# A change to a kernel

A Trainium2 kernel in raw Bass. Each change is traced through the code before it is run; then its result is given, and at the end why.

## The inputs

From the reference program:

~~~python
kernel_name = 'mk_dlrm_tower_d1_rec_r8_456d15'
~~~

The reference program's inputs, by name, type and shape:

~~~text
dense_ctx: float32 [2048, 16]
ids: int32 [2048, 39]
tbl_0: float32 [1000, 16]
tbl_1: float32 [1000, 16]
tbl_2: float32 [12500, 16]
tbl_3: float32 [1000, 16]
tbl_4: float32 [12500, 16]
tbl_5: float32 [1250, 16]
tbl_6: float32 [1000, 16]
tbl_7: float32 [12500, 16]
tbl_8: float32 [1000, 16]
tbl_9: float32 [125000, 16]
tbl_10: float32 [125000, 16]
tbl_11: float32 [12500, 16]
tbl_12: float32 [12500, 16]
tbl_13: float32 [125000, 16]
tbl_14: float32 [125000, 16]
tbl_15: float32 [125000, 16]
tbl_16: float32 [1250, 16]
tbl_17: float32 [1000, 16]
tbl_18: float32 [12500, 16]
tbl_19: float32 [12500, 16]
tbl_20: float32 [1000, 16]
tbl_21: float32 [1250, 16]
tbl_22: float32 [125000, 16]
tbl_23: float32 [1250, 16]
tbl_24: float32 [1250, 16]
tbl_25: float32 [12500, 16]
tbl_26: float32 [1000, 16]
tbl_27: float32 [125000, 16]
tbl_28: float32 [125000, 16]
tbl_29: float32 [1000, 16]
tbl_30: float32 [125000, 16]
tbl_31: float32 [125000, 16]
tbl_32: float32 [1250, 16]
tbl_33: float32 [1250, 16]
tbl_34: float32 [1000, 16]
tbl_35: float32 [125000, 16]
tbl_36: float32 [1000, 16]
tbl_37: float32 [125000, 16]
tbl_38: float32 [1000, 16]
W_top1: float32 [208, 512]
b_top1: float32 [512]
W_top2: float32 [512, 256]
b_top2: float32 [256]
W_top3: float32 [256, 1]
L0_rec_W0: float32 [128, 1521]
L0_rec_b0: float32 [128]
L0_rec_W1: float32 [128, 2496]
L0_rec_b1: float32 [128]
~~~

## The kernel

This version passes the check below. Parts that the changes do not touch are left out, as marked.

~~~python
from collections import namedtuple
from contextlib import ExitStack
import concourse.bass as bass
import numpy as np
from concourse import mybir
F32 = mybir.dt.float32
F32R = mybir.dt.float32r
I32 = mybir.dt.int32
ALU = mybir.AluOpType
ACT = mybir.ActivationFunctionType
AX_X = mybir.AxisListType.X
P = 128
B, F, D = 2048, 39, 16
H1, OUT = 64, 128
TILES = B // P
HALVES = 2
DH = D // HALVES
COLS = P * DH
BANK = 512
NBANK = COLS // BANK
GROUPS = 3
P0 = GROUPS * F
SHIFT_BASE_STEP = [(0, 1), (3, 1), (6, 1), (0, 0), (17, 0)]
NX = len(SHIFT_BASE_STEP)
X_ORDER = (3, 0, 1, 2, 4)
LEFT = (NX, NX)
LEFT_PARTS = [(h, q) for h in range(HALVES) for q in range(NBANK)]
LEFT_ROWS = P // len(LEFT_PARTS)
LEFT_BASE, LEFT_APART = 18, 4
SPARE, SPARE_STEP = 10, 2
SPARE_FROM = {0: 19, 1: 20, 2: 21, 3: 0, 4: 1}
ROWS0 = P0 + SPARE
LANDED = 16 * 2
LEFT_LANDED = 16 * 2 * len(LEFT_PARTS)
XROWS = max([b + s * (GROUPS - 1) + F for b, s in SHIFT_BASE_STEP] + [LEFT_ROWS - 2 + LEFT_BASE + LEFT_APART + 1]
            + [f + SPARE_STEP * (SPARE - 1) + 1 for f in SPARE_FROM.values()])
XD = F * D
PIECES = -(-XD // P)
LAST_PIECE = XD - (PIECES - 1) * P
AGAIN = -(-(XROWS - F) * D // P)
assert 0 < AGAIN < PIECES
X_WRITES = 3
HOT_ROWS = 125
HOT = ((1000, 4), (1000, 4), (1000, 4), (1250, 4), (1250, 3))
SIDE = 4
HOT_CHUNKS = [v // HOT_ROWS for v, _ in HOT]
HOT_SIDES = [sides for _, sides in HOT]
HOT_FIELDS = sum(HOT_SIDES)
HOT_AT = [sum(HOT_SIDES[:m]) for m in range(len(HOT))]
HOT_TABLE_AT = [sum(c * n * D for c, n in zip(HOT_CHUNKS[:m], HOT_SIDES)) for m in range(len(HOT))]
HOT_TABLES = sum(c * n * D for c, n in zip(HOT_CHUNKS, HOT_SIDES))
HOT_COUNTS = sorted(set(HOT_CHUNKS))
HOT_COUNT_AT = {c: sum(HOT_COUNTS[:n]) for n, c in enumerate(HOT_COUNTS)}
HOT_TABLE_PARTS = (slice(0, HOT_TABLE_AT[3]), slice(HOT_TABLE_AT[3], HOT_TABLES))
HOT_BATCHES = ((0, 3), (3, 5))
POOLED = F - HOT_FIELDS
FIRST_PIECES = -(-POOLED * D // P)
FIRST_LAST = POOLED * D - (FIRST_PIECES - 1) * P
POOLED_AGAIN = min(XROWS - F, POOLED) * D
HOT_AGAIN = max(0, -(-(XROWS - F - POOLED) // SIDE))
assert all(v == HOT_ROWS * c for (v, _), c in zip(HOT, HOT_CHUNKS)) and HOT_AGAIN <= HOT_BATCHES[0][1]
def field_order(sizes):
    hot = []
    for v, sides in HOT:
        hot += [f for f in range(F) if sizes[f] == v and f not in hot][:sides]
    return [f for f in range(F) if f not in hot] + hot
RY, RX, UY, VX = 4, 5, 16, 8
# ... lines 68 to 71 left out
MOST = 3
S_FREE = ((1, 0, 2), NBANK * 4), ((4, 3), NBANK * 8)
def steps_of(units, split_at):
    return [(units[n - 1] if n - 1 in split_at else None, unit)
            for n, unit in enumerate(units) if n not in split_at]
STEPS0 = [steps_of(units, SPLIT_AT0) for units in UNITS0]
STEPS1 = steps_of(UNITS1, SPLIT_AT1)
def parts(unit):
    return (tuple(range(NBANK)),) if len(unit) * NBANK <= MOST else tuple((q,) for q in range(NBANK))
def granules(steps):
    return [(unit, banks, split) for first, second in steps for unit, split in ((first, True), (second, False))
            if unit is not None for banks in parts(unit)]
REDUCE_AT = 1
FIRST_HOOK = 0
AHEAD = NBANK
NUNIT = 6
SPLIT_BANKS = 9
SPLIT_AT = (0, 3, 6, 0, 3, 5, 7, 3)
WT1_USED, FEAT_USED = 4, 1
HID1, HID2 = 512, 256
M1, M2 = HID1 // P, HID2 // P
QB = B // BANK
TILES_PER_Q = TILES // QB
EMBS, IDS = 2, 3
SMALL = {"hot_counts": sum(HOT_COUNTS), "b0": 1, "b1": 1, "bt1": M1, "bt2": M2, "wt3": M2}
SMALL_AT = {name: sum(list(SMALL.values())[:n]) for n, name in enumerate(SMALL)}
Count = namedtuple("Count", "units plains splits")
def size(steps):
    formed = granules(steps)
    splits = sum(split for _, _, split in formed)
    return Count(len(formed), len(formed) - splits, splits)
def kinds(steps):
    return [split for _, _, split in granules(steps)]
def plus(*counts):
    return Count(*(sum(column) for column in zip(*counts)))
def split_granules(steps):
    return [(n + 1, unit) for n, (unit, _, split) in enumerate(granules(steps)) if split]
def shares_banks(order):
    unit = [unit for _, unit in split_granules(STEPS1)]
    held = [set(range(at, at + len(one))) for at, one in zip(SPLIT_AT, unit)]
    return max((n for n in range(order) if held[n] & held[order]), default=None)
C0, C1 = size(STEPS0[0]), size(STEPS1)
assert size(STEPS0[1]) == C0
PROLOGUE = Count(0, 0, 0)
L0_ODD = C0
L1_EVEN = plus(C0, C0)
L0_EVEN = L1_LAST = plus(C0, C0, C1)
L1_ODD = plus(C0, C0, C1, C0)
FIRST_L1, FIRST_L0_ODD = C0, plus(C0, C1)
PER_TILE = plus(C0, C0, C1, C1)
assert PER_TILE.units % NUNIT == 0 and C0.splits == 0 and C1.splits == len(SPLIT_AT)
ALL = plus(*[PER_TILE] * TILES)
def before(i, turn):
    return Count(*(i * per + at for per, at in zip(PER_TILE, turn)))
def products_of(steps, split):
    return sorted(pair for step in steps for pair in (step[0] if split else step[1]) or ())
PLAIN0 = products_of(STEPS0[0], False)
PLAIN1, SPLIT1 = products_of(STEPS1, False), products_of(STEPS1, True)
def interaction_kernel(nc, *, dense_t, ids, hot_ids, hot_tables, small, tables, w0_plain, w1_plain, w1_split,
                       wt1, wt2, ident, out):
    with ExitStack() as ctx:
        def sb(name, shape, dt=F32):
            return ctx.enter_context(nc.sbuf_tensor(name, shape, dt))
        def ps(name, shape):
            return ctx.enter_context(nc.psum_tensor(name, shape, F32))
        def sem(name):
            return ctx.enter_context(nc.semaphore(name))
        x_dram = nc.dram_tensor("x_rows", [TILES, XD + AGAIN * P, P], F32, kind="ExternalOutput").ap()
        ident_sb = sb("ident_sb", [P, P])
        ids_ring = sb("ids_ring", [P, IDS, F], I32)
        emb = [sb(f"emb{n}", [P, XD]) for n in range(EMBS)]
        x_stage = sb("x_stage", [P, PIECES, P])
        head_tiles = sb("x_tiles", [P, NX, COLS])
        x_tiles = head_tiles[0:P0]
        x_rows0 = head_tiles[0:ROWS0]
        left_tiles = sb("left_tiles", [P, 2, BANK])
        s_tiles = sb("s_tiles", [P, RX, COLS])
        t_tiles = sb("t_tiles", [P, HALVES, RY, COLS])
        unit_ring = sb("unit_ring", [P, NUNIT, MOST, BANK])
        high_ring = sb("high_ring", [P, SPLIT_BANKS, BANK], F32R)
        low_ring = sb("low_ring", [P, SPLIT_BANKS, BANK], F32R)
        hidden = sb("hidden", [H1, COLS])
        direct0 = sb("direct0", [P, COLS])
        direct1 = sb("direct1", [P, HALVES, COLS])
        w0_sb = sb("w0_sb", [P, len(PLAIN0), OUT])
        w1_sb = sb("w1_sb", [P, len(PLAIN1), OUT])
        w1_high = sb("w1_high", [P, len(SPLIT1), OUT], F32R)
        w1_low = sb("w1_low", [P, len(SPLIT1), OUT], F32R)
        small_sb = sb("small_sb", [P, sum(SMALL.values())])
# ... lines 161 to 173 left out
        ones_sb = t_tiles[0:1, 1].rearrange("p j c -> p (j c)")[:, HOT_FIELDS * P:HOT_FIELDS * P + HOT_ROWS]
        s_room, x_room = (tiles[0:HOT_ROWS].rearrange("p k c -> p (k c)") for tiles in (s_tiles, head_tiles))
        unit_room = units_flat[0:HOT_ROWS, 4 * BANK:]
        one_hot = [part[:, 0:n * c * P].rearrange("p (g c b) -> p g c b", g=n, b=P)
# ... lines 178 to 233 left out
        second_x = [sem(f"second_x{j}") for j in range(NX)]
        s_loaded = [sem(f"s_loaded{k}") for k in range(RX)]
        t_loaded = [[sem(f"t_loaded{h}_{j}") for j in range(RY)] for h in range(HALVES)]
        units_formed = sem("units_formed")
        highs_formed = sem("highs_formed")
        lows_formed = sem("lows_formed")
        plains_used = sem("plains_used")
# ... lines 241 to 265 left out
        CONSTS_LANDED = 16 * len(consts)
        HOT_WRITTEN = 16 * (len(HOT_BATCHES) * SIDE + (SIDE if HOT_AGAIN > 0 else 0) + 1)
        block = ctx.enter_context(nc.Block())
        def x_view(i, h, j):
            base, step = SHIFT_BASE_STEP[j]
            rows = x_dram[i]
            return bass.AP(rows.tensor, rows.offset + base * (D * P) + h * COLS,
                           [[D * P, F], [step * D * P, GROUPS], [1, COLS]])
        def spare_view(i, h, j):
            rows = x_dram[i]
            return bass.AP(rows.tensor, rows.offset + SPARE_FROM[j] * (D * P) + h * COLS,
                           [[SPARE_STEP * D * P, SPARE], [1, COLS]])
        def left_view(i, h, side, q):
            rows = x_dram[i]
            at = rows.offset + h * COLS + q * BANK
            if side == 0:
                return bass.AP(rows.tensor, at, [[D * P, LEFT_ROWS], [1, BANK]])
            return bass.AP(rows.tensor, at + LEFT_BASE * (D * P),
                           [[2 * D * P, LEFT_ROWS // 2], [LEFT_APART * D * P, 2], [1, BANK]])
        def left_rows(n):
            return slice(n * LEFT_ROWS, (n + 1) * LEFT_ROWS)
        def s_view(i, h, k):
            rows = x_dram[i]
            return bass.AP(rows.tensor, rows.offset + k * (D * P) + h * COLS,
                           [[0, UY], [RX * D * P, VX], [1, COLS]])
        def t_view(j):
            return hidden[j:H1:RY, :].unsqueeze(1).broadcast_to([UY, VX, COLS])
        @block.sync
        def _(sp):
# ... lines 295 to 301 left out
            def write_x(i):
                def to(line, count, lines=P):
                    return x_dram[i, line:line + (count - 1) * P + lines].rearrange("(t p) b -> p t b", p=lines)
                whole, again = to(0, PIECES - 1), to(XD, AGAIN)
                last = to((PIECES - 1) * P, 1, LAST_PIECE)
                sp.wait_ge(x_staged, i + 1)
                sp.dma_start(whole, x_stage[:, 0:PIECES - 1, :]).then_inc(x_written, 16)
                sp.dma_start(last, x_stage[0:LAST_PIECE, PIECES - 1:PIECES, :]).then_inc(x_written, 16)
                sp.dma_start(again, x_stage[:, 0:AGAIN, :]).then_inc(x_written, 16)
            def load_x(i, h, last_use):
                written = i * (16 * X_WRITES) + 16 * X_WRITES
                views = [x_view(i, h, j) for j in range(NX)]
                spares = [spare_view(i, h, j) for j in range(NX)]
                lefts = [(n, side, left_view(i, part, side, q)) for n, (part, q) in enumerate(LEFT_PARTS)
                         for side in range(2)] if h == 0 else []
                sp.wait_ge(units_formed, last_use)
                sp.wait_ge(x_written, written)
                for j in X_ORDER:
                    sp.dma_start(x_tiles[:, j, :], views[j]).then_inc(x_loaded[j], 16)
                    sp.dma_start(head_tiles[P0:ROWS0, j, :], spares[j]).then_inc(x_loaded[j], 16)
                for n, side, view in lefts:
                    sp.dma_start(left_tiles[left_rows(n), side, :], view).then_inc(left_loaded, 16)
            def write_first_x():
                def to(line, count, lines=P):
                    return x_dram[0, line:line + (count - 1) * P + lines].rearrange("(t p) b -> p t b", p=lines)
                whole = FIRST_PIECES - 1
                sp.wait_ge(x_staged, 1)
                sp.dma_start(to(0, whole), x_stage[:, 0:whole, :]).then_inc(x_written, 16)
                sp.dma_start(to(whole * P, 1, FIRST_LAST), x_stage[0:FIRST_LAST, whole:whole + 1, :])\
                    .then_inc(x_written, 16)
                sp.wait_ge(x_written, 16 * X_WRITES)
                sp.wait_ge(hot_written, HOT_WRITTEN)
            def load_first_x():
                for j in X_ORDER:
                    sp.dma_start(x_tiles[:, j, :], x_view(0, 0, j)).then_inc(x_loaded[j], 16)
            def load_second_x():
                for j in X_ORDER:
                    tile = spare_right if j == NX - 1 else spare_head[:, j, :]
                    sp.dma_start(tile[0:P0, :], x_view(0, 1, j)).then_inc(second_x[j], 16)
                    sp.dma_start(tile[P0:ROWS0, :], spare_view(0, 1, j)).then_inc(second_x[j], 16)
            def load_s(i, h, done=None, turn=None):
                views = [s_view(i, h, k) for k in range(RX)]
                for ks, formed in S_FREE:
                    if turn is not None:
                        sp.wait_ge(units_formed, before(done, turn).units + formed)
                    for k in ks:
                        sp.dma_start(s_tiles[:, k, :], views[k]).then_inc(s_loaded[k], 16)
            def load_second_s(ks, formed):
                sp.wait_ge(units_formed, FIRST_L1.units + formed)
                for k in ks:
                    sp.dma_start(s_tiles[:, k, :], s_view(0, 1, k)).then_inc(s_loaded[k], 16)
            def load_t(i, h):
                sp.wait_ge(hidden_ready, 2 * i + h + 1)
                for j in range(RY):
                    sp.dma_start(t_tiles[:, h, j, :], t_view(j)).then_inc(t_loaded[h][j], 16)
            write_first_x()
            load_first_x()
            sp.wait_ge(x_loaded[X_ORDER[3]], LANDED)
            load_s(0, 0)
            load_t(0, 0)
            sp.wait_ge(feat_zeroed, 1)
            load_second_x()
            sp.dma_start(feat_b[0:D, :], dense_t).then_inc(dense_in, 16)
            write_x(1)
            load_x(1, 0, FIRST_L1.units)
            load_second_s(*S_FREE[0])
            load_t(0, 1)
            load_second_s(*S_FREE[1])
            load_x(1, 1, L1_ODD.units)
            load_t(1, 0)
            load_s(1, 0, 0, L1_ODD)
            write_x(2)
            def tile(i):
                load_x(i + 1, 0, before(i, L1_EVEN).units)
                load_t(i, 1)
                load_s(i, 1, i, L1_EVEN)
                load_x(i + 1, 1, before(i, L1_ODD).units)
                load_t(i + 1, 0)
                load_s(i + 1, 0, i, L1_ODD)
            tile(1)
            with sp.Fori(2, TILES - 1) as i:
                write_x(i + 1)
                tile(i)
            i = TILES - 1
            load_t(i, 1)
            load_s(i, 1, i, L1_EVEN)
            sp.wait_ge(units_formed, before(TILES - 1, L1_EVEN).units)
            sp.dma_start(wt1_sb, wt1).then_inc(head_weights_in, 16)
            sp.dma_start(wt2_sb, wt2).then_inc(head_weights_in, 16)
            sp.wait_ge(y_ready, 1)
            sp.dma_start(out.rearrange("(q b) o -> q (b o)", q=QB), y_sb).then_inc(y_out, 16)
            sp.wait_ge(y_out, 16)
        @block.gpsimd
        def _(pool):
            def gather(i):
                pool.sem_inc(gather_begun, 1)
                for f in range(F if i > 0 else POOLED):
                    nc.gpsimd.indirect_dma_start(
                        out=emb[i % EMBS][:, f * D:(f + 1) * D], out_offset=None, in_=tables[f],
                        in_offset=bass.IndirectOffsetOnAxis(ap=ids_ring[:, i % IDS, f:f + 1], axis=0),
                    ).then_inc(gathered[i % EMBS], 16)
            pool.wait_ge(first_ids_in, 16)
            for i in range(TILES):
                if i >= EMBS:
                    pool.wait_ge(x_transposed, i - EMBS + 1)
                if i > 0:
                    pool.wait_ge(ids_in, i * 16)
# ... lines 409 to 412 left out
        def _(pe):
            def transpose_x(rows):
                pe.sem_inc(transpose_begun, 1)
                for t in range(PIECES):
                    lines = P if t < PIECES - 1 else LAST_PIECE
                    last = nc.tensor.transpose(ps_x[0:lines, t * P:(t + 1) * P], rows[:, t * P:t * P + lines],
                                               ident_sb[:])
                last.then_inc(x_transposed, 1)
            def transpose_first(rows):
                pe.sem_inc(transpose_begun, 1)
                pe.wait_ge(hot_formed, HOT_AT[2])
                for t in range(FIRST_PIECES):
                    lines = P if t < FIRST_PIECES - 1 else FIRST_LAST
                    last = nc.tensor.transpose(ps_x[0:lines, t * P:(t + 1) * P], rows[:, t * P:t * P + lines],
                                               ident_sb[:])
                last.then_inc(x_transposed, 1)
            def spread_ids():
                pe.wait_ge(ones_ready, 1)
                for m, sides in enumerate(HOT_SIDES):
                    if m in (0, 2):
                        pe.wait_ge(hot_row_ready, m // 2 + 1)
                    nc.tensor.matmul(hot_numbers[m], ones_sb, hot_row[:, HOT_AT[m] * P:(HOT_AT[m] + sides) * P],
                                     start=True, stop=True).then_inc(hot_spread, 1)
            def take_hot():
                for m, (chunks, sides) in enumerate(zip(HOT_CHUNKS, HOT_SIDES)):
# ... lines 438 to 449 left out
                    mm.then_inc(hot_taken, 1)
            def keep_busy(count):
                for _ in range(count):
                    nc.tensor.matmul(ps_1[:, 0:BANK], ident_sb[:], w1_sb[:, 0:BANK // OUT, :], start=True, stop=True)
            def left_part(slot):
                weights = w0_sb[:, PLAIN0.index(LEFT), :]
                for n, (h, q) in enumerate(LEFT_PARTS):
                    rows = left_rows(n)
                    mm = nc.tensor.matmul(ps_0[h][:, q * BANK:(q + 1) * BANK], weights[rows], unit_ring[rows, slot, 0, :],
                                          start=(h == 1), stop=(h == 0))
                mm.then_inc(plains_used, 1)
            def plain(acc, granule, weights, order, slot, rows, first, last):
                unit, banks, _ = granule
                if unit == [LEFT]:
                    left_part(slot)
                    return
                for n, pair in enumerate(unit):
                    for at, q in enumerate(banks):
                        mm = nc.tensor.matmul(acc[:, q * BANK:(q + 1) * BANK], weights[0:rows, order.index(pair), :],
                                              unit_ring[0:rows, slot, n * len(banks) + at, :],
                                              start=(first and n == 0), stop=(last and n == len(unit) - 1))
                mm.then_inc(plains_used, 1)
            def split(acc, granule, high, low, order, at, last):
                unit, (q,), _ = granule
                for n, pair in enumerate(unit):
                    passes = ((high, high_ring), (low, high_ring), (high, low_ring))
                    for m, (weights, ring) in enumerate(passes):
                        mm = nc.tensor.matmul(acc[:, q * BANK:(q + 1) * BANK], weights[:, order.index(pair), :],
                                              ring[:, at + n, :], start=False,
                                              stop=(last and n == len(unit) - 1 and m == 2))
                mm.then_inc(splits_used, 1)
            def layer(acc, steps, rows, weights, orders, done, turn, split_first=False, hook=None, hook_at=0, begun_before=False):
                whole, high, low = weights
                splits = formed = 0
                for step, (split_unit, plain_unit) in enumerate(steps):
                    end = step == len(steps) - 1
# ... lines 486 to 489 left out
                    def plain_part(n, last):
                        pe.wait_ge(units_formed, done.units + (formed + n + 1))
                        plain(acc, part[n], whole, orders[0], (turn.units + formed + n) % NUNIT, rows,
                              step == 0 and not begun_before, last)
                    def split_part(n, last):
                        pe.wait_ge(lows_formed, done.splits + (begun + n + 1))
                        split(acc, part[n], high, low, orders[1], SPLIT_AT[begun + n], last)
                    if not of_split:
                        for n in of_plain:
                            plain_part(n, end)
                    elif end and split_first:
                        for n in of_split:
                            split_part(n, False)
                        for n in of_plain:
                            plain_part(n, True)
                    else:
                        for n, m in zip(of_plain, of_split):
                            plain_part(n, False)
                            split_part(m, end)
                    formed += len(part)
                    splits += len(of_split)
                    if step == hook_at and hook is not None:
                        hook()
            def layer0(i, turn, h, evacuated=None):
                def right_half_free():
                    if evacuated is not None:
                        pe.wait_ge(l0_evacuated, evacuated)
                layer(ps_0[h], STEPS0[h], ROWS0, (w0_sb, None, None), (PLAIN0, None), before(i, turn), turn,
                      hook=right_half_free if h == 0 else None, hook_at=len(STEPS0[h]) - 2, begun_before=(h == 1))
            def layer1(i, turn, split_first=False, hook=None, hook_at=0):
                layer(ps_1, STEPS1, P, (w1_sb, w1_high, w1_low), (PLAIN1, SPLIT1), before(i, turn), turn,
                      split_first, hook, hook_at)
            spread_ids()
            take_hot()
            pe.wait_ge(consts_in, CONSTS_LANDED)
            pe.wait_ge(gathered[0], 16 * POOLED)
            transpose_first(emb[0])
            pe.wait_ge(weights_summed, 1)
            pe.wait_ge(weights_split, 1)
            def as_x_arrives():
                for j in X_ORDER[:3]:
                    pe.wait_ge(x_loaded[j], LANDED)
                    keep_busy(2)
            as_x_arrives()
            layer0(0, PROLOGUE, 0)
            keep_busy(4)
            pe.wait_ge(t_loaded[0][0], 16)
            keep_busy(3)
            def layer0_odd(i, turn=L0_ODD):
                layer0(i, turn, 1)
            def layer1_even(i, turn=L1_EVEN, hook=None, hook_at=0):
                pe.wait_ge(l1_evacuated, i * HALVES + 1)
                layer1(i, turn, hook=hook, hook_at=hook_at)
            def layer0_even(i):
                pe.wait_ge(l0_evacuated, i * HALVES + 1)
                layer0(i, L0_EVEN, 0, i * HALVES + 2)
            def layer1_odd(i, turn=L1_ODD, split_first=False, hook=None, hook_at=0):
                pe.wait_ge(l1_evacuated, i * HALVES + 2)
                layer1(i, turn, split_first, hook, hook_at)
            def next_x(i, n, count):
                pe.wait_ge(x_staged, i)
                pe.wait_ge(gathered[n], count)
                transpose_x(emb[n])
            layer1_even(0, FIRST_L1, hook=lambda: next_x(1, 1, 16 * F), hook_at=FIRST_HOOK)
            layer0_odd(0, FIRST_L0_ODD)
            layer0_even(0)
            layer1_odd(0)
            next_x(2, 0, 16 * (POOLED + F))
            layer0_odd(1)
            layer1_even(1)
            layer0_even(1)
            layer1_odd(1)
            next_x(3, 1, 2 * 16 * F)
            layer0_odd(2)
            layer1_even(2)
            layer0_even(2)
            layer1_odd(2)
            with pe.Fori(0, (TILES - 1 - 3) // EMBS) as turn:
                for n in range(EMBS):
                    i = turn * EMBS + (n + 3)
                    next_x(i + 1, n, turn * (16 * F) + 16 * (2 * F + (POOLED if n == 0 else F)))
                    layer0_odd(i)
                    layer1_even(i)
                    layer0_even(i)
                    layer1_odd(i)
            i = TILES - 1
            layer0_odd(i)
            layer1_even(i)
            layer1_odd(i, L1_LAST, split_first=True)
            def three_passes(out, high, low, moving_high, moving_low, first, last):
                nc.tensor.matmul(out, high, moving_high, start=first, stop=False)
                nc.tensor.matmul(out, low, moving_high, start=False, stop=False)
                return nc.tensor.matmul(out, high, moving_low, start=False, stop=last)
            def head1(q):
                pe.wait_ge(feat_lows_formed, 2 * (q + 1))
                for m in range(M1):
                    if q > 0:
                        pe.wait_ge(h1_ready, M1 * (q - 1) + m + 1)
                    part = slice(m * P, (m + 1) * P)
                    for kt in range(2):
                        mm = three_passes(head_banks[m], wt1_high[:, kt, part], wt1_low[:, kt, part],
                                          feat_high[:, kt, :], feat_low[:, kt, :], kt == 0, kt == 1)
                    mm.then_inc(h1_summed, 1)
            def head2(q):
                if q > 0:
                    pe.wait_ge(h2_ready, M2 * q)
                for kt in range(M1):
                    pe.wait_ge(h1_lows_formed, M1 * q + kt + 1)
                    for m in range(M2):
                        part = slice(m * P, (m + 1) * P)
                        mm = three_passes(head_banks[M1 + m], wt2_high[:, kt, part], wt2_low[:, kt, part],
                                          h1_high[:, kt, :], h1_low[:, kt, :], kt == 0, kt == M1 - 1)
                    mm.then_inc(h1_used, 1)
            def head3():
                for kt in range(M2):
                    for q in range(QB):
                        pe.wait_ge(h2_ready, M2 * q + kt + 1)
                        at = q * (P // QB)
                        mm = nc.tensor.matmul(head_banks[M1 + M2][at:at + 1, :], wt3_sb[:, kt:kt + 1],
                                              h2_sb[:, q, kt, :], start=(kt == 0), stop=(kt == M2 - 1))
                        if kt == M2 - 1:
                            mm.then_inc(y_summed, 1)
# ... lines 612 to 623 left out
        def _(act):
            def stage_x(i):
                act.wait_ge(x_transposed, i + 1)
                whole = (PIECES - 1) * P
                nc.scalar.activation(x_stage[:, 0:PIECES - 1, :].rearrange("p t b -> p (t b)"), ps_x[:, 0:whole],
                                     ACT.Copy)
                nc.scalar.activation(x_stage[0:LAST_PIECE, PIECES - 1, :], ps_x[0:LAST_PIECE, whole:whole + P],
                                     ACT.Copy).then_inc(x_staged, 1)
            def prepare_hot():
                act.wait_ge(hot_ids_in, 16)
                middle = HOT_AT[2] * P
                for part in (slice(0, middle), slice(middle, HOT_FIELDS * P)):
                    nc.scalar.activation(hot_row[:, part], hot_ids_sb[:, part], ACT.Copy).then_inc(hot_row_ready, 1)
            def write_hot(batch):
                begin, end = HOT_BATCHES[batch]
                act.wait_ge(hot_staged, batch + 1)
                def lines(line, count):
                    rows = x_dram[0]
                    return bass.AP(rows.tensor, rows.offset + line * P, [[P, D], [SIDE * D * P, count], [1, P]])
# ... lines 643 to 650 left out
            def stage_hot(batch):
                begin, end = HOT_BATCHES[batch]
                act.wait_ge(hot_taken, end)
                for g in range(SIDE):
                    rows = slice(g * 32, g * 32 + D)
                    count = sum(sides > g for sides in HOT_SIDES[begin:end])
                    last = nc.scalar.activation(hot_stage[rows, begin * P:(begin + count) * P],
                                                hot_ps[batch][rows, 0:count * P], ACT.Copy)
                last.then_inc(hot_staged, 1)
            def stage_first():
                whole = (FIRST_PIECES - 1) * P
                act.wait_ge(x_transposed, 1)
                nc.scalar.activation(x_stage[:, 0:FIRST_PIECES - 1, :].rearrange("p t b -> p (t b)"),
                                     ps_x[:, 0:whole], ACT.Copy)
                nc.scalar.activation(x_stage[0:FIRST_LAST, FIRST_PIECES - 1, :], ps_x[0:FIRST_LAST, whole:whole + P],
                                     ACT.Copy).then_inc(x_staged, 1)
            def write_first_again():
                def to(line, count, lines=P):
                    return x_dram[0, line:line + (count - 1) * P + lines].rearrange("(t p) b -> p t b", p=lines)
                whole = POOLED_AGAIN // P
                rest = POOLED_AGAIN - whole * P
                act.wait_ge(x_staged, 1)
                act.dma_start(to(XD, whole), x_stage[:, 0:whole, :]).then_inc(x_written, 16)
                act.dma_start(to(XD + whole * P, 1, rest), x_stage[0:rest, whole:whole + 1, :]).then_inc(hot_written, 16)
                act.wait_ge(x_written, 16 * X_WRITES)
                act.wait_ge(hot_written, HOT_WRITTEN)
            def load_first_x():
                for j in X_ORDER:
                    act.dma_start(head_tiles[P0:ROWS0, j, :], spare_view(0, 0, j)).then_inc(x_loaded[j], 16)
                act.wait_ge(x_loaded[X_ORDER[2]], LANDED)
                for n, (h, q) in enumerate(LEFT_PARTS):
                    for side in range(2):
                        act.dma_start(left_tiles[left_rows(n), side, :], left_view(0, h, side, q))\
                            .then_inc(left_loaded, 16)
            def highs1(i, turn, which):
                done = before(i, turn)
                for order, (formed, unit) in list(enumerate(split_granules(STEPS1)))[which]:
                    shared = shares_banks(order)
                    free = done.splits if shared is None else done.splits + (shared + 1)
                    at = slice(SPLIT_AT[order], SPLIT_AT[order] + len(unit))
                    act.wait_ge(units_formed, done.units + formed)
                    if not isinstance(free, int) or free > 0:
                        act.wait_ge(splits_used, free)
                    nc.scalar.activation(high_ring[:, at, :],
                                         unit_ring[:, (turn.units + formed - 1) % NUNIT, 0:len(unit), :],
                                         ACT.Copy).then_inc(highs_formed, 1)
            def move_sums0(i):
                act.wait_ge(sums0, i + 1)
                nc.scalar.activation(feat_b[H1:P, bass.ds(i * P, P)], direct0_sums[0:H1, :],
                                     ACT.Copy).then_inc(sums0_moved, 1)
            def evacuate0(i, turn, tile, h):
                for j in range(RY):
                    if h == 1:
                        act.wait_ge(t_loaded[0][j], (tile + 1) * 16)
                    elif not (isinstance(tile, int) and tile == 0):
                        act.wait_ge(t_loaded[1][j], tile * 16)
                act.wait_ge(plains_used, before(i, turn).plains + C0.plains)
                nc.scalar.activation(hidden[0:H1, :], ps_0[h][0:H1, :], ACT.Relu, bias=b0_sb[0:H1]).then_inc(hidden_ready, 1)
                if h == 0 and not (isinstance(tile, int) and tile == 0):
                    act.wait_ge(sums0, tile)
                nc.scalar.activation(direct0[h * H1:(h + 1) * H1, :].rearrange("p (b d) -> p d b", d=DH), ps_0[h][H1:P, :].rearrange("p (d b) -> p d b", d=DH),
                                     ACT.Relu, bias=b0_sb[H1:P]).then_inc(l0_evacuated, 1)
            def evacuate1(i, turn, h):
                if turn == L1_LAST:
                    act.wait_ge(plains_used, before(i, turn).plains + C1.plains)
                else:
                    act.wait_ge(splits_used, before(i, turn).splits + C1.splits)
                if h == 0 and not (isinstance(i, int) and i == 0):
                    act.wait_ge(sums1, i)
                nc.scalar.activation(direct1[:].rearrange("p h c -> p (h c)").rearrange("p (b d) -> p d b", d=D)[:, h * DH:(h + 1) * DH, :], ps_1[:].rearrange("p (d b) -> p d b", d=DH),
                                     ACT.Relu, bias=b1_sb).then_inc(l1_evacuated, 1)
            act.sem_inc(l1_evacuated, 1)
            prepare_hot()
            stage_hot(0)
            write_hot(0)
            act.wait_ge(consts_in, CONSTS_LANDED)
            nc.scalar.activation(w1_high[:], w1_split_in, ACT.Copy).then_inc(weights_high, 1)
            stage_hot(1)
            write_hot(1)
            stage_first()
            write_first_again()
            load_first_x()
            evacuate0(0, PROLOGUE, 0, 0)
            def next_x(i):
                act.wait_ge(x_written, i * (16 * X_WRITES))
                stage_x(i)
            def tile(i):
                next_x(i + 1)
                highs1(i, L1_EVEN, slice(0, AHEAD))
                evacuate0(i, L0_ODD, i, 1)
                highs1(i, L1_EVEN, slice(AHEAD, None))
                move_sums0(i)
                evacuate1(i, L1_EVEN, 0)
                highs1(i, L1_ODD, slice(0, AHEAD))
                evacuate0(i, L0_EVEN, i + 1, 0)
                highs1(i, L1_ODD, slice(AHEAD, None))
                evacuate1(i, L1_ODD, 1)
            staged_at = AHEAD * (FIRST_HOOK + 2)
            highs1(0, FIRST_L1, slice(0, staged_at))
            stage_x(1)
            highs1(0, FIRST_L1, slice(staged_at, None))
            evacuate1(0, FIRST_L1, 0)
            evacuate0(0, FIRST_L0_ODD, 0, 1)
            highs1(0, L1_ODD, slice(0, AHEAD))
            evacuate0(0, L0_EVEN, 1, 0)
            move_sums0(0)
            highs1(0, L1_ODD, slice(AHEAD, None))
            evacuate1(0, L1_ODD, 1)
            tile(1)
            with act.Fori(2, TILES - 1) as i:
                tile(i)
            i = TILES - 1
            highs1(i, L1_EVEN, slice(0, AHEAD))
            evacuate0(i, L0_ODD, i, 1)
            highs1(i, L1_EVEN, slice(AHEAD, None))
            move_sums0(i)
            evacuate1(i, L1_EVEN, 0)
            highs1(i, L1_LAST, slice(None))
            def feat_highs(q):
                act.wait_ge(sums0_joined, TILES_PER_Q * (q + 1))
                act.wait_ge(sums1, TILES_PER_Q * (q + 1))
                if q == 0:
                    act.wait_ge(splits_used, ALL.splits - FEAT_USED)
                else:
                    act.wait_ge(h1_summed, M1 * q)
                for kt, feat in enumerate((feat_a, feat_b)):
                    nc.scalar.activation(feat_high[:, kt, :], feat[:, q * BANK:(q + 1) * BANK],
                                         ACT.Copy).then_inc(feat_highs_formed, 1)
            def take1(q):
                for m in range(M1):
                    act.wait_ge(h1_summed, M1 * q + m + 1)
                    if q > 0:
                        act.wait_ge(h1_lows_formed, M1 * (q - 1) + m + 1)
                    nc.scalar.activation(h1_sb[:, m, :], head_banks[m], ACT.Relu,
                                         bias=bt1_sb[:, m:m + 1]).then_inc(h1_ready, 1)
                    act.wait_ge(h1_ready, M1 * q + m + 1)
                    if q > 0:
                        act.wait_ge(h1_used, M1 * (q - 1) + m + 1)
                    nc.scalar.activation(h1_high[:, m, :], h1_sb[:, m, :], ACT.Copy).then_inc(h1_highs_formed, 1)
            def take2(q):
                act.wait_ge(h1_used, M1 * (q + 1))
                for m in range(M2):
                    nc.scalar.activation(h2_sb[:, q, m, :], head_banks[M1 + m], ACT.Relu,
                                         bias=bt2_sb[:, m:m + 1]).then_inc(h2_ready, 1)
            act.wait_ge(splits_used, ALL.splits - WT1_USED)
            act.wait_ge(head_weights_in, 32)
# ... lines 797 to 800 left out
            nc.scalar.activation(wt2_high, wt2_sb, ACT.Copy).then_inc(wt2_high_ready, 1)
            evacuate1(i, L1_LAST, 1)
            for q in range(QB):
                take1(q)
# ... lines 805 to 808 left out
        def _(dve):
            def form_left(slot):
                nc.vector.tensor_tensor(unit_ring[:, slot, 0, :], left_tiles[:, 0, :], left_tiles[:, 1, :],
                                        ALU.mult).then_inc(units_formed, 1)
            def form(out, granule, left, right):
                unit, banks, _ = granule
                cols = slice(banks[0] * BANK, (banks[-1] + 1) * BANK)
                def operand(tiles, indices):
                    if set(indices) == {NX - 1} and tiles is spare:
                        if len(indices) == 1:
                            return spare_right[0:ROWS0, cols].rearrange("p (q c) -> p q c", c=BANK)
                        return spare_right[0:ROWS0, cols].unsqueeze(1).broadcast_to([ROWS0, len(indices), BANK])
                    if len(indices) == 1:
                        return tiles[:, indices[0], cols].rearrange("p (q c) -> p q c", c=BANK)
                    if len(set(indices)) == 1:
                        one = tiles[:, indices[0], cols].unsqueeze(1)
                        return one.broadcast_to([one.shape[0], len(indices), BANK])
                    return tiles[:, indices[0]:indices[-1] + 1, cols]
                nc.vector.tensor_tensor(out[:, 0:len(unit) * len(banks), :], operand(left, [a for a, _ in unit]),
                                        operand(right, [b for _, b in unit]), ALU.mult).then_inc(units_formed, 1)
            def layer(steps, rows, left, right, done, turn, previous, arrived, between=(), reduce_at=REDUCE_AT):
                recent = kinds(previous)
                plains = splits = formed = lows = 0
                def slot_free():
                    last = recent[-NUNIT:]
                    if len(last) < NUNIT:
                        return
                    if last[0]:
                        dve.wait_ge(lows_formed, done.splits + (splits - sum(last[1:])))
                    else:
                        dve.wait_ge(plains_used, done.plains + (plains - (NUNIT - 1 - sum(last[1:]))))
                for step, (split_unit, plain_unit) in enumerate(steps):
                    whole = []
                    for granule in granules([(split_unit, plain_unit)]):
                        unit, _, is_split = granule
                        arrived(unit)
                        slot_free()
                        slot = unit_ring[0:rows, (turn.units + formed) % NUNIT]
                        if unit == [LEFT]:
                            form_left((turn.units + formed) % NUNIT)
                        else:
                            form(slot, granule, left, right)
                        formed += 1
                        recent.append(is_split)
                        if is_split:
# ... lines 854 to 857 left out
                        if whole:
                            at = slice(SPLIT_AT[lows], SPLIT_AT[lows] + len(split_unit))
                            dve.wait_ge(highs_formed, done.splits + (lows + 1))
                            nc.vector.tensor_tensor(low_ring[0:rows, at, :], whole.pop(0),
                                                    high_ring[0:rows, at, :].bitcast(F32),
                                                    ALU.subtract).then_inc(lows_formed, 1)
                            lows += 1
                    if step >= reduce_at and step - reduce_at < len(between):
                        for work in between[step - reduce_at]:
                            work()
            def layer0(i, turn, tile, h, previous=STEPS1):
                waited = set()
                first = isinstance(tile, int) and tile == 0
                second = first and h == 1
                nth = 1 if first else tile * HALVES + h
                def arrived(unit):
                    if unit == [LEFT]:
                        dve.wait_ge(left_loaded, (tile + 1) * LEFT_LANDED)
                        return
                    for j in sorted({j for pair in unit for j in pair} - waited):
                        if second:
                            dve.wait_ge(second_x[j], LANDED)
                        else:
                            dve.wait_ge(x_loaded[j], nth * LANDED)
                        waited.add(j)
                tiles = spare if second else x_rows0
                layer(STEPS0[h], ROWS0, tiles, tiles, before(i, turn), turn, previous, arrived)
            def layer1(i, turn, h, between=(), previous=None, reduce_at=REDUCE_AT):
                waited = set()
                if previous is None:
                    previous = STEPS1 + STEPS0[1 - h]
                def arrived(unit):
                    for k, j in unit:
                        if ("s", k) not in waited:
                            dve.wait_ge(s_loaded[k], (i * HALVES + h + 1) * 16)
                        if ("t", j) not in waited:
                            dve.wait_ge(t_loaded[h][j], (i + 1) * 16)
                        waited.update((("s", k), ("t", j)))
                layer(STEPS1, P, s_tiles, t_tiles[:, h], before(i, turn), turn, previous,
                      arrived, between, reduce_at)
            def sum0(i):
                dve.wait_ge(l0_evacuated, i * HALVES + 2)
                if not (isinstance(i, int) and i == 0):
                    dve.wait_ge(sums0_joined, i)
                nc.vector.tensor_reduce(direct0_sums[:],
                                        direct0[:].rearrange("p (b d) -> p b d", d=DH), AX_X,
                                        ALU.add).then_inc(sums0, 1)
            def sum1(i):
                dve.wait_ge(l1_evacuated, i * HALVES + 3)
                nc.vector.tensor_reduce(feat_a[:, bass.ds(i * P, P)],
                                        direct1[:].rearrange("p h c -> p (h c)").rearrange("p (b d) -> p b d", d=D),
                                        AX_X, ALU.add).then_inc(sums1, 1)
            def sums_of(before_last, last):
                return (((lambda: sum1(before_last),) if before_last is not None else ()),
                        (lambda: sum0(last),))
            def join_sums0(i):
                dve.wait_ge(sums0_moved, i + 1)
                own = feat_b[H1:P, bass.ds(i * P, P)]
                nc.vector.tensor_tensor(own, own, direct0_sums[H1:P, :], ALU.add).then_inc(sums0_joined, 1)
            def joins_of(i):
                return ((lambda: join_sums0(i),),)
            spare = spare_head[0:ROWS0]
            nc.vector.memset(ones_sb, 1.0).then_inc(ones_ready, 1)
            dve.wait_ge(small_in, 16)
            for m, (chunks, sides) in enumerate(zip(HOT_CHUNKS, HOT_SIDES)):
                counts = hot_counts_sb[:, HOT_COUNT_AT[chunks]:HOT_COUNT_AT[chunks] + chunks]
                dve.wait_ge(hot_spread, m + 1)
                if m >= 3:
                    dve.wait_ge(hot_taken, m - 2)
                for g in range(sides):
                    number = hot_numbers[m][:, g * P:(g + 1) * P].unsqueeze(1)
                    nc.vector.tensor_tensor(one_hot[m][:, g, :, :], number.broadcast_to([HOT_ROWS, chunks, P]),
                                            counts.unsqueeze(2).broadcast_to([HOT_ROWS, chunks, P]),
                                            ALU.is_equal).then_inc(hot_formed, 1)
            dve.wait_ge(consts_in, CONSTS_LANDED)
            nc.vector.tensor_tensor(w0_sb[:], w0_plain_in[:, 0], w0_plain_in[:, 1], ALU.add).then_inc(weights_summed, 1)
            dve.wait_ge(weights_high, 1)
            nc.vector.tensor_tensor(w1_low[:], w1_split_in, w1_high[:].bitcast(F32), ALU.subtract)\
                .then_inc(weights_split, 1)
            nc.vector.memset(feat_b[0:H1, :], 0.0).then_inc(feat_zeroed, 1)
            dve.wait_ge(weights_summed, 1)
            dve.wait_ge(weights_split, 1)
            layer0(0, PROLOGUE, 0, 0, previous=())
            layer1(0, FIRST_L1, 0, previous=STEPS0[0])
            layer0(0, FIRST_L0_ODD, 0, 1)
            layer0(0, L0_EVEN, 1, 0, previous=STEPS1 + STEPS0[1])
            layer1(0, L1_ODD, 1, ((lambda: sum0(0),), (), (lambda: join_sums0(0),)), STEPS0[1] + STEPS0[0], reduce_at=0)
            with dve.Fori(1, TILES - 1) as i:
                layer0(i, L0_ODD, i, 1)
                layer1(i, L1_EVEN, 0, sums_of(i - 1, i))
                layer0(i, L0_EVEN, i + 1, 0)
                layer1(i, L1_ODD, 1, joins_of(i))
            i = TILES - 1
            layer0(i, L0_ODD, i, 1)
            layer1(i, L1_EVEN, 0, sums_of(i - 1, i))
            layer1(i, L1_LAST, 1, joins_of(i), previous=STEPS1)
            def feat_lows(q):
                for kt, feat in enumerate((feat_a, feat_b)):
                    dve.wait_ge(feat_highs_formed, 2 * q + kt + 1)
                    nc.vector.tensor_tensor(feat_low[:, kt, :], feat[:, q * BANK:(q + 1) * BANK],
                                            feat_high[:, kt, :].bitcast(F32),
                                            ALU.subtract).then_inc(feat_lows_formed, 1)
            def h1_lows(q):
                for m in range(M1):
                    dve.wait_ge(h1_highs_formed, M1 * q + m + 1)
                    nc.vector.tensor_tensor(h1_low[:, m, :], h1_sb[:, m, :], h1_high[:, m, :].bitcast(F32),
                                            ALU.subtract).then_inc(h1_lows_formed, 1)
            def take_y():
                dve.wait_ge(y_summed, QB)
                nc.vector.tensor_copy(y_rows, head_banks[M1 + M2]).then_inc(y_ready, 1)
            dve.wait_ge(wt1_high_ready, 1)
            nc.vector.tensor_tensor(wt1_low, wt1_sb, wt1_high.bitcast(F32), ALU.subtract).then_inc(wt1_split, 1)
            feat_lows(0)
            sum1(i)
            dve.wait_ge(wt2_high_ready, 1)
            nc.vector.tensor_tensor(wt2_low, wt2_sb, wt2_high.bitcast(F32), ALU.subtract).then_inc(wt2_split, 1)
            for q in range(QB):
                h1_lows(q)
                if q + 1 < QB:
                    feat_lows(q + 1)
            take_y()
def shifts(j, r):
    base, step = SHIFT_BASE_STEP[j]
    return [(r + base + step * g) % F for g in range(GROUPS)]
def layer0_rows():
    places = []
    for n, (a, b) in enumerate(PLAIN0):
# ... lines 985 to 1006 left out
def layer1_rows():
    pairs = PLAIN1 + SPLIT1
    place = np.full((P, len(pairs)), -1)
    for p in range(P):
        u, v = divmod(p, VX)
        for n, (k, j) in enumerate(pairs):
            if RX * v + k < F:
                place[p, n] = (RY * u + j) * F + RX * v + k
    return place
def rows_or_zero(w, place):
    laid = np.zeros(place.shape + (w.shape[0],), w.dtype)
    laid[place >= 0] = w.T[place[place >= 0]]
    return laid
def lines_of(rows):
    return np.concatenate([rows, np.zeros((P - rows.shape[0], rows.shape[1]), rows.dtype)], axis=0)
def kernel(**inputs):
# ... lines 1023 to 1056 left out
    aps = {name: nc.dram_tensor(name, x.shape, mybir.dt.from_np(x.dtype), kind="ExternalInput").ap()
           for name, x in arrays.items()}
    out = nc.dram_tensor("out_y", (B, 1), F32, kind="ExternalOutput").ap()
# ... lines 1060 to 1065 left out
~~~

## The check

Each version is built for the chip and then run in the instruction-level simulator with its race detector on. The run must end, and the outputs must be finite and agree with the reference within bounds. A version can fail by a data race, a semaphore race, a deadlock, NaN or inf, wrong values, a read of memory that it has not written, or a refusal by the build. The simulator fills memory that was never written with NaN and refuses most reads of bytes that still belong to an earlier tile.

## Change 1, to the kernel above

~~~diff
--- before.py
+++ after.py
@@ -117,7 +117,6 @@
 L1_EVEN = plus(C0, C0)
 L0_EVEN = L1_LAST = plus(C0, C0, C1)
 L1_ODD = plus(C0, C0, C1, C0)
-FIRST_L1, FIRST_L0_ODD = C0, plus(C0, C1)
 PER_TILE = plus(C0, C0, C1, C1)
 assert PER_TILE.units % NUNIT == 0 and C0.splits == 0 and C1.splits == len(SPLIT_AT)
 ALL = plus(*[PER_TILE] * TILES)
@@ -347,7 +346,7 @@
                     for k in ks:
                         sp.dma_start(s_tiles[:, k, :], views[k]).then_inc(s_loaded[k], 16)
             def load_second_s(ks, formed):
-                sp.wait_ge(units_formed, FIRST_L1.units + formed)
+                sp.wait_ge(units_formed, L1_EVEN.units + formed)
                 for k in ks:
                     sp.dma_start(s_tiles[:, k, :], s_view(0, 1, k)).then_inc(s_loaded[k], 16)
             def load_t(i, h):
@@ -357,15 +356,18 @@
             write_first_x()
             load_first_x()
             sp.wait_ge(x_loaded[X_ORDER[3]], LANDED)
-            load_s(0, 0)
+            load_second_x()
+            for k in S_FREE[0][0]:
+                sp.dma_start(s_tiles[:, k, :], s_view(0, 0, k)).then_inc(s_loaded[k], 16)
             load_t(0, 0)
+            for k in S_FREE[1][0]:
+                sp.dma_start(s_tiles[:, k, :], s_view(0, 0, k)).then_inc(s_loaded[k], 16)
+            load_t(0, 1)
             sp.wait_ge(feat_zeroed, 1)
-            load_second_x()
             sp.dma_start(feat_b[0:D, :], dense_t).then_inc(dense_in, 16)
             write_x(1)
-            load_x(1, 0, FIRST_L1.units)
+            load_x(1, 0, C0.units)
             load_second_s(*S_FREE[0])
-            load_t(0, 1)
             load_second_s(*S_FREE[1])
             load_x(1, 1, L1_ODD.units)
             load_t(1, 0)
@@ -532,9 +534,6 @@
                     keep_busy(2)
             as_x_arrives()
             layer0(0, PROLOGUE, 0)
-            keep_busy(4)
-            pe.wait_ge(t_loaded[0][0], 16)
-            keep_busy(3)
             def layer0_odd(i, turn=L0_ODD):
                 layer0(i, turn, 1)
             def layer1_even(i, turn=L1_EVEN, hook=None, hook_at=0):
@@ -550,8 +549,8 @@
                 pe.wait_ge(x_staged, i)
                 pe.wait_ge(gathered[n], count)
                 transpose_x(emb[n])
-            layer1_even(0, FIRST_L1, hook=lambda: next_x(1, 1, 16 * F), hook_at=FIRST_HOOK)
-            layer0_odd(0, FIRST_L0_ODD)
+            layer0_odd(0)
+            layer1_even(0, hook=lambda: next_x(1, 1, 16 * F), hook_at=FIRST_HOOK)
             layer0_even(0)
             layer1_odd(0)
             next_x(2, 0, 16 * (POOLED + F))
@@ -746,14 +745,15 @@
                 highs1(i, L1_ODD, slice(AHEAD, None))
                 evacuate1(i, L1_ODD, 1)
             staged_at = AHEAD * (FIRST_HOOK + 2)
-            highs1(0, FIRST_L1, slice(0, staged_at))
+            highs1(0, L1_EVEN, slice(0, AHEAD))
+            evacuate0(0, L0_ODD, 0, 1)
+            highs1(0, L1_EVEN, slice(AHEAD, staged_at))
             stage_x(1)
-            highs1(0, FIRST_L1, slice(staged_at, None))
-            evacuate1(0, FIRST_L1, 0)
-            evacuate0(0, FIRST_L0_ODD, 0, 1)
+            highs1(0, L1_EVEN, slice(staged_at, None))
+            move_sums0(0)
+            evacuate1(0, L1_EVEN, 0)
             highs1(0, L1_ODD, slice(0, AHEAD))
             evacuate0(0, L0_EVEN, 1, 0)
-            move_sums0(0)
             highs1(0, L1_ODD, slice(AHEAD, None))
             evacuate1(0, L1_ODD, 1)
             tile(1)
@@ -938,10 +938,10 @@
             dve.wait_ge(weights_summed, 1)
             dve.wait_ge(weights_split, 1)
             layer0(0, PROLOGUE, 0, 0, previous=())
-            layer1(0, FIRST_L1, 0, previous=STEPS0[0])
-            layer0(0, FIRST_L0_ODD, 0, 1)
-            layer0(0, L0_EVEN, 1, 0, previous=STEPS1 + STEPS0[1])
-            layer1(0, L1_ODD, 1, ((lambda: sum0(0),), (), (lambda: join_sums0(0),)), STEPS0[1] + STEPS0[0], reduce_at=0)
+            layer0(0, L0_ODD, 0, 1, previous=STEPS0[0])
+            layer1(0, L1_EVEN, 0, sums_of(None, 0), previous=STEPS0[0] + STEPS0[1])
+            layer0(0, L0_EVEN, 1, 0)
+            layer1(0, L1_ODD, 1, joins_of(0))
             with dve.Fori(1, TILES - 1) as i:
                 layer0(i, L0_ODD, i, 1)
                 layer1(i, L1_EVEN, 0, sums_of(i - 1, i))
~~~

### Trace

1. The hunks, in order.
   - Constants `FIRST_L1`, `FIRST_L0_ODD` removed; tile 0 uses `L1_EVEN` = 2·C0 and `L0_ODD` = C0.
   - SP: `load_second_s` threshold. `load_second_x` moves ahead of the s/t loads and ahead of `feat_zeroed`. `load_s(0, 0)` is split around `load_t(0, 0)`, `load_t(0, 1)` moves up, and `load_x(1, 0)` takes `C0.units`.
   - PE: two `keep_busy` calls and the `t_loaded[0][0]` wait go; layer 0 half 1 now precedes layer 1 half 0 (ps_0[1], ps_1).
   - ACT: `evacuate0(…, 0, 1)` goes after two highs, and `move_sums0(0)` before `evacuate1`.
   - DVE: the same reorder; `sum0(0)` goes into layer 1 even, the join into `joins_of(0)`.

2. Do all engines agree on the order? DVE: L0h0 (0), L0h1 (C0), L1h0 (2C0), L0h0 of tile 1 (2C0+C1), L1h1 (3C0+C1). PE: `layer0(0, PROLOGUE, 0)`, `layer0_odd(0)`, `layer1_even(0, …)`, `layer0_even(0)`, `layer1_odd(0)` with the default turns. ACT uses the same turns. Slots are `(turn.units + formed) % NUNIT` on all three. They agree, and the sequence equals that of the steady tile. No remaining printed line names either removed constant; lines left out were not changed.

3. Slot reuse on DVE. `layer0(0, L0_ODD, 0, 1, previous=STEPS0[0])`: all earlier units are plain, and the wait is `done.plains + (plains - 5)` with done = C0, which frees the unit six back. Layer 1 gets `STEPS0[0] + STEPS0[1]`, both plain. The tile-1 L0h0 takes the default `STEPS1`, which holds 8 split units and more, at least six in all; L1_ODD takes `STEPS1 + STEPS0[0]`. Each list describes what was really formed just before. Closed by `last = recent[-NUNIT:]`.

4. Does the early handshake deadlock? SP issues second_x, s(1,0,2), then waits `hidden_ready` 1. That comes from `evacuate0(0, PROLOGUE, 0, 0)`, whose `plains_used` = C0.plains needs `weights_summed`, `weights_split`, x_loaded and left_loaded. The left loads come from ACT before that evacuation. SP then issues t half 0, s(4,3), and waits `hidden_ready` 2.
   ACT reaches that evacuation after `highs1(0, L1_EVEN, slice(0, AHEAD))`, two highs, which need the first layer 1 units. Those need s_loaded ≥ 16 and t_loaded[0] ≥ 16, and every such DMA is issued before SP's blocking wait. DVE reaches layer 1 after layer 0 half 1, whose `second_x` DMAs were also issued. PE consumes half 1 without any ACT wait. No cycle.

5. `sum0(0)` sits at DVE step 2 of layer 1 even: `sums_of(None, 0)` is `((), (sum0,))` with reduce_at 1. It waits `l0_evacuated` 2. ACT does that evacuation after two highs, with `t_loaded[0][j]` ≥ 16 and `plains_used` ≥ 2·C0.plains. Highs 3 and 4 follow it, and DVE needs those at step 1 at the earliest; none of the evacuation's inputs depends on DVE step 1. It proceeds.

6. `stage_x(1)` comes after highs 0 to 3 (`staged_at` = 2·2 = 4). It needs `x_transposed` 2, from the PE hook after step 0. High 3 shares ring space with order 0 (both at 0), so it needs `splits_used` 1, delivered in PE step 0, before the hook. The hook waits x_staged 1 and gathered[1] ≥ 16·39, which do not rest on later ACT work. The x_stage overwrite is covered by `act.wait_ge(x_written, 16 * X_WRITES)` and `act.wait_ge(hot_written, HOT_WRITTEN)` in `write_first_again`. Highs from order 4 follow, as PE goes on after the hook.

7. Sums. `move_sums0(0)` waits sums0 ≥ 1 after all highs have been issued, so DVE can pass step 2. The join in L1_ODD waits `sums0_moved` 1, and `sum0(1)` in the loop waits `sums0_joined` 1. `evacuate0(0, L0_EVEN, 1, 0)` waits sums0 ≥ 1 before it overwrites direct0's half 0, and `t_loaded[1][j]` ≥ 16 before it overwrites hidden. That t load was issued by SP before write_x(1). `sum1(0)` stays in the loop, waiting `l1_evacuated` 3; `evacuate1(1, L1_EVEN, 0)` waits sums1 ≥ 1. Closed.

8. SP reuse of tiles. `load_x(1, 0, C0.units)` has the same number as the old FIRST_L1.units; x half 0 and LEFT were read by the first C0 units. `load_second_s` waits 2·C0 + 8, then 2·C0 + 16: the S_FREE offsets now count from the true start of layer 1 even. With the old base the tiles would be overwritten too soon, so the edit matches. `load_x(1, 1, L1_ODD.units)` waits until the tile-1 half 0 units are formed. `load_t(1, 0)` waits `hidden_ready` 3, which follows PE's use of layer 1 even, so t half 0 is free.

9. `load_t(0, 1)` writes t_tiles half 1. If spare_head lies there (its definition is left out), are its readers done? `hidden_ready` 2 follows `plains_used` = 2·C0.plains, hence PE's use of every half 1 unit and DVE's reads of the spares. Ordered.

10. PSUM. `left_part` begins both halves of ps_0, half 1 with `start=(h == 1)`; layer 0 half 1 then accumulates with begun_before. Nothing now falls between them on ps_0[1]. By the Trainium skill's PSUM page, a first_mm clears bits over its own bank and written quadrants, so layer 1's starts on ps_1 do not reach ps_0. `layer0_even(0)` waits l0_evacuated 1 and its hook waits 2 before LEFT restarts half 1. ps_1 is free by `act.sem_inc(l1_evacuated, 1)`; keep_busy on it precedes layer 1 in PE order. Dropping the PE wait on t_loaded[0][0] loses no guard, since DVE's `arrived` and ACT's evacuation wait on that semaphore themselves.

11. The riskiest move: `load_second_x` no longer follows `feat_zeroed`. What orders the earlier users of spare_head and spare_right? SP has waited x_written, hot_written and `x_loaded[X_ORDER[3]]` ≥ 32. Those imply that the hot matmuls, hot_row, ones_sb and the staging are finished, and that ACT passed the w1_high copy. They do not imply DVE's `weights_summed`, `weights_split` or the feat_b memset.
    So a race would need w0_plain_in, w1_split_in or feat_b[0:H1] to lie under the spares. Those definitions are left out. Indirect evidence: hot_row and ones_sb occupy partition 0 of t half 1 for about 10 KiB, which leaves little room there for full-height weight staging. A spare_right inside feat_b would meet `sp.dma_start(feat_b[0:D, :], dense_t)`, issued in the old code right after the spare loads with no wait, so it is not there. `feat_zeroed` is still needed by the dense load and still stands before it. spare_right over w1_split_in stays possible, but nothing printed shows it.

12. Semaphore values. s_loaded[k] receives 16 for half 0 once, then 32 after the threshold; t_loaded[1] receives 16 once; second_x[j] receives 32 once. Each later increment is ordered behind the readers' wait. Nothing overlaps.

13. Weighing. The reorder makes tile 0 follow the steady schedule, and counts, slots and handshakes agree on all four engines. The riskiest new access is the early `load_second_x`; for the hot data it is closed by `sp.wait_ge(hot_written, HOT_WRITTEN)` and the x_loaded wait, while for the weight staging it rests on a placement not printed. The forecast is a pass, with a data race as the main alternative.

Verdict before the run: it passes the check (chance of passing: 75 in 100).

### Result

The version passed the check. It also gave the right result on a Trainium2 chip.

## Why change 1 passed

A near version failed with a data race:

~~~text
RaceCondition: Single-core race (core 0)
WRITE(unit_ring) without proper synchronization with prior op READ(unit_ring) which is PE instruction #270, but this WRITE is only synchronized with PE instructions through #269.
Prior Instruction I-2648 :  PE Matmult wait:S[units_formed]>=22 out=[dt.float32@ps_1_set+512:[[1024, 128], [1, 512]]] in=[dt.float32@unit_ring_set+4608:[[9216, 128], [1, 512]], dt.float32@w1_sb_set+768:[[1280, 128], [1, 128]]] start_tensor_calc=False stop_tensor_calc=False tile_size=(128, 128) tile_position=(0, 0) 
[cut]
~~~

From that version to this one:

~~~diff
--- before.py
+++ after.py
@@ -941,6 +941,6 @@
             layer0(0, L0_ODD, 0, 1, previous=STEPS0[0])
             layer1(0, L1_EVEN, 0, sums_of(None, 0), previous=STEPS0[0] + STEPS0[1])
-            layer0(0, L0_EVEN, 1, 0, previous=STEPS1 + STEPS0[1])
-            layer1(0, L1_ODD, 1, joins_of(0), previous=STEPS1 + STEPS0[0])
+            layer0(0, L0_EVEN, 1, 0)
+            layer1(0, L1_ODD, 1, joins_of(0))
             with dve.Fori(1, TILES - 1) as i:
                 layer0(i, L0_ODD, i, 1)
~~~

The order of tile 0's layers changed, so DVE's record of the previous occupants of `unit_ring` had to change too. `slot_free` picks its semaphore and its count from `recent[-NUNIT:]`, which starts as `kinds(previous)`. Before `layer0(0, L0_EVEN, 1, 0)`, DVE has now just formed layer 1, whose granules mix plain and split. The default `previous=STEPS1` says so.

The near version passed `STEPS1 + STEPS0[1]`, which ends in the all-plain layer 0 half that really came before layer 1. `granules` puts the plain unit of each step last, so if that half holds at least five units, the first wait becomes `plains_used` at `done.plains - 5`. With s splits among the last five real units, a plain unit six back needs `done.plains - (5 - s)`, so the wait is s too low.

The message fits. PE's read waits for `units_formed` 22, uses `w1_sb` and `ps_1` (a plain layer 1 product), and reads `unit_ring` at 4608 = 3·1536, which is slot (22 - 1) % 6 = 3. The write is ordered only through PE #269, while the read is #270. The writer is not named; likely it is unit 28. The other differing line passes `STEPS1 + STEPS0[0]`, exactly the default for h = 1, so it is inert. The deciding rule comes from the code: `previous` must describe the units formed last.

The trace in hindsight. The forecast was right. Step 3 decided it: it tests the `previous` lists against the real order and ends "Each list describes what was really formed just before", which is where the near version broke. It did not work out what a wrong list would cost. Steps 2 and 8 close the matching turn numbers and the s thresholds. One sentence of step 10 is false: `left_part` does not begin both halves of ps_0. Its `start=(h == 1), stop=(h == 0)` starts only half 1 and ends the group of half 0, which the earlier products began. The step's conclusion about half 1 does not depend on this. Step 11 rests on placements left out (`spare_head`, `spare_right`, the weight staging) and on a guess about where `hot_row` lies; the clean run settles its race doubt as far as the detector sees. Step 6 rests on left-out `UNITS1` and `SPLIT_AT1` for a split granule in PE step 0, and step 10 on left-out `UNITS0` for where LEFT falls.

To carry over. When layers of a software-pipelined kernel are reordered, check that every list or count describing earlier ring occupants, here `previous`, names the units formed immediately before, in their real order and kinds, since it selects both the semaphore and the value waited for.
